# A change to a kernel

A Trainium2 kernel in raw Bass. Each change is traced through the code before it is run; then its result is given, and at the end why.

## The inputs

From the reference program:

~~~python
kernel_name = 'mk_seq_postln_d2_jaxref_r8_5e0c7b'
~~~

The reference program's inputs, by name, type and shape:

~~~text
L0_attn_x: float32 [4, 512, 256]
L0_attn_q_kernel: float32 [256, 256]
L0_attn_k_kernel: float32 [256, 64]
L0_attn_v_kernel: float32 [256, 64]
L0_attn_out_kernel: float32 [256, 256]
L0_ffn_w_gating: float32 [2, 256, 1024]
L0_ffn_w_linear: float32 [1024, 256]
L1_attn_Wq: float32 [256, 1024]
L1_attn_Wk: float32 [256, 1024]
L1_attn_Wv: float32 [256, 2048]
L1_attn_Wg: float32 [256, 2048]
L1_attn_Ws: float32 [256, 1024]
L1_attn_Wo: float32 [2048, 256]
L1_attn_g_norm_weight: float32 [128]
L1_ffn_SU_ug: float32 [256]
L1_ffn_SU_dp: float32 [1024]
L1_ffn_Wscale_ug: float32 [2048]
L1_ffn_Wscale_dp: float32 [256]
L1_ffn_W_up: float32 [1024, 256]
L1_ffn_W_gate: float32 [1024, 256]
L1_ffn_W_down: float32 [256, 1024]
~~~

## The kernel

This version passes the check below. Parts that the changes do not touch are left out, as marked.

~~~python
import numpy as np
import concourse.bass as bass
from concourse import mybir
from contextlib import ExitStack
BATCH, T, C = 4, 512, 256
TOK = 128
NCH = T // TOK
KT = C // 128
HEADS, KV, HD = 16, 4, 16
QK = C + KV * HD
QKV = C + 2 * KV * HD
FF = 1024
FT = FF // 128
H1, DK, DV = 16, 64, 128
PAIRS = H1 // 2
QKS, VG = 3 * 128, 4 * 128
LN_EPS, RMS_EPS, GNORM_EPS = 1e-5, 1e-6, 1e-5
CLAMP = 32.0
W_SCALE = 256.0
def build_program(nc, a, out):
    f32, f16, bf16, f8 = mybir.dt.float32, mybir.dt.float16, mybir.dt.bfloat16, mybir.dt.float8e4
    i32, u16 = mybir.dt.int32, mybir.dt.uint16
    MAGIC = 1.5 * 2.0 ** 20
    MAGIC_B16 = 1.5 * 2.0 ** 4
    ALU, ACT, AX = mybir.AluOpType, mybir.ActivationFunctionType, mybir.AxisListType
    ctx = ExitStack()
    with ctx:
        def sb(name, shape, dt=f32):
            return ctx.enter_context(nc.sbuf_tensor(name + "_sb", shape, dt))
        def sem(name):
            return ctx.enter_context(nc.semaphore(name))
# ... lines 32 to 48 left out
        A_WORDS, B_WORDS = 16384, 25650
# ... lines 50 to 52 left out
        def view(words, pattern=None, **kw):
            v = region_b[:, at[0]:at[0] + words]
            at[0] += words
            assert at[0] <= B_WORDS
            return v.rearrange(pattern, **kw) if pattern else v
        q4t = region_a[:, 0:8192].bitcast(f16).rearrange("p (b h t) -> p b h t", b=BATCH, h=8)
        kzt = region_a[:, 8192:16384].bitcast(f16).rearrange("p (b k z t) -> p b k z t", b=BATCH, k=KV, z=2)
# ... lines 60 to 70 left out
        ssq0 = view(8, "p (k c) -> p k c", k=2)
        var0 = view(8, "p (k c) -> p k c", k=2)
        rstd0 = view(8, "p (k c) -> p k c", k=2)
        v_all = view(BATCH * NCH * KV * 32, "p (b k c d) -> p b k c d", b=BATCH, k=KV, c=NCH)
        v_now = view(NCH * 32, "p (c d) -> p c d", c=NCH)
        prep_at = at[0]
        qkn = view(NCH * QK, "p (c n) -> p c n", c=NCH)
        rope_a = view(NCH * QK, "p (c n) -> p c n", c=NCH)
        rope_b = view(NCH * QK, "p (c n) -> p c n", c=NCH)
        q4 = view(NCH * HEADS * 64 // 2).bitcast(f16).rearrange("p (c h z d) -> p c h z d", c=NCH, h=HEADS, z=4)
        kz = view(NCH * KV * 256 // 2).bitcast(f16).rearrange("p (c k z d) -> p c k z d", c=NCH, k=KV, z=16)
        at[0] = prep_at
        probs = view(4 * 2 * T, "p (s z t) -> p s z t", s=4, z=2)
        enc_sb = view(T)
        rden = view(16)
        w_magic = view(1024)
        at[0] = phase2_at
        enc_now = view(NCH * C, "p (c n) -> p c n", c=NCH)
        enc_t = region_a[:, A_WORDS - KT * T:].rearrange("p (k t) -> p k t", k=KT)
# ... lines 90 to 101 left out
        W_PART = KT * PAIRS * (QKS + VG) // BATCH
# ... lines 103 to 139 left out
        def view_a(words, k=None):
            v = region_a[:, at_a[0]:at_a[0] + words]
            at_a[0] += words
            return v.rearrange("p (k n) -> p k n", k=k) if k else v
# ... lines 144 to 146 left out
        wd_raw = view_a(FT * C, FT)
        su_ug = view_a(KT)
        su_dp = view_a(FT)
        ws_ug = view_a(2 * FT)
        ws_dp = view_a(C)
        assert at_a[0] <= KT * PAIRS * (QKS + VG)
        ps = ctx.enter_context(nc.psum_tensor("ps", [128, 8, 512], f32))
        names = """consts_loaded w0_loaded ident_cast
            xt0_loaded qkv_done ssq_done var_done rstd_done v_copied qn_done ropeparts_done rope_done
            hi_done lo_done q4t_placed kz_placed q4t_copied kzt_copied pads_done kz_zeroed
            v_staged scores_done exp_done probs_free enc_copied enc_turned rden_done enc_done
            ff0_loaded w_magic_ready w_sum_ready w_raw_used enc_staged enc0_turned enc0_t_ready out0_done
            res_ready bn_ready moments_ready ln_var_ready ln_rstd_ready ln_ready
            x_magic_ready x_sum_ready x_b16_ready xb_turned xt_b16_ready gate0_done up0_done gate0_rounded up0_rounded gelu_ready hid_ready
            exp2_ready magic_ready hid_sum_ready hid_r_ready down0_done
            w1_loaded w1_scaled w1_hi_ready w1_split wo_loaded gnorm_folded xs_staged x_turned xt_ready xt_lo_ready
            q_done k_done s_done vg_done q_ready k_ready s_clipped e_ready vg_read gate_ready
            a_done a_masked k_turned e_turned ktok_ready etok_ready csum_ready cinv_ready
            dv_done dk_done statek_ready statev_ready ok_done okn_ready ok_turned top_ready shifted_ready
            pv_ready total_ready pv_turned pc_ready b_done b_masked o_done ssq1_ready total2_ready var1_ready
            gain_ready og_ready og_turned ot_ready wo_done
            w2_loaded wu_done wu_scaled wd_done wd_stage x4_staged x4_turned xt4_ready gate1_done up1_done silu_ready
            hid1_ready down1_done out_stored""".split()
        S = {n: sem(n) for n in names}
        (consts_loaded, w0_loaded, ident_cast, xt0_loaded, qkv_done, ssq_done, var_done, rstd_done, v_copied,
         qn_done, ropeparts_done, rope_done, hi_done, lo_done, q4t_placed, kz_placed, q4t_copied, kzt_copied,
         pads_done, kz_zeroed, v_staged, scores_done, exp_done, probs_free, enc_copied, enc_turned, rden_done,
         enc_done, ff0_loaded, w_magic_ready, w_sum_ready, w_raw_used, enc_staged, enc0_turned, enc0_t_ready,
         out0_done, res_ready, bn_ready, moments_ready, ln_var_ready, ln_rstd_ready, ln_ready, x_magic_ready,
         x_sum_ready, x_b16_ready, xb_turned, xt_b16_ready, gate0_done, up0_done, gate0_rounded, up0_rounded,
         gelu_ready, hid_ready, exp2_ready, magic_ready, hid_sum_ready, hid_r_ready, down0_done, w1_loaded,
         w1_scaled, w1_hi_ready, w1_split, wo_loaded, gnorm_folded, xs_staged, x_turned, xt_ready,
         xt_lo_ready, q_done, k_done, s_done, vg_done, q_ready, k_ready, s_clipped, e_ready, vg_read,
         gate_ready, a_done, a_masked, k_turned, e_turned, ktok_ready, etok_ready, csum_ready, cinv_ready,
         dv_done, dk_done, statek_ready, statev_ready, ok_done, okn_ready, ok_turned, top_ready,
         shifted_ready, pv_ready, total_ready, pv_turned, pc_ready, b_done, b_masked, o_done, ssq1_ready,
         total2_ready, var1_ready, gain_ready, og_ready, og_turned, ot_ready, wo_done, w2_loaded, wu_done,
         wu_scaled, wd_done, wd_stage, x4_staged, x4_turned, xt4_ready, gate1_done, up1_done, silu_ready,
         hid1_ready, down1_done, out_stored) = [S[n] for n in names]
        UNITS = BATCH * KV
        PAIRSTEPS = 2 * NCH
        PRIMED = (qkv_done, enc0_turned, x_turned, s_done, rope_done, kz_placed, hid_ready,
                  gate_ready, hid1_ready, rstd_done, hi_done, enc_turned, ln_ready, e_ready,
                  cinv_ready, pc_ready, total2_ready, var1_ready, kzt_copied, q4t_copied, enc_copied,
                  enc_done, xt_b16_ready, res_ready, up0_rounded, b_masked, ot_ready, og_ready)
        def primed(count):
            return count + 1
        TAIL, FRONT = 0, 1
        def ln_power(pool, n, s=TAIL):
            pool.wait_ge(ln_var_ready, n + 1)
            nc.gpsimd.tensor_tensor(ln_rstd[:, s], ln_var[:, s], half[:, 0:NCH], ALU.pow).then_inc(ln_rstd_ready, 1)
        def layer_norm_steps(dve, n, dst, s=TAIL):
            def statistics():
                dve.wait_ge(res_ready, primed(n + 1))
                for c in range(NCH):
                    last = nc.vector.bn_stats(bn[:, s, c, :], res[s][:, c, :])
                last.then_inc(bn_ready, 1)
            def variance():
                dve.wait_ge(bn_ready, n + 1)
                nc.vector.memset(wait_carrier[:, :], 0.0)
                for c in range(NCH):
                    last = nc.vector.bn_aggr(moments[:, s, c, :], bn[:, s, c, :])
                last.then_inc(moments_ready, 1)
                dve.wait_ge(moments_ready, n + 1)
                nc.vector.tensor_scalar(ln_var[:, s].unsqueeze(2), moments[:, s, :, 1:2], LN_EPS, None,
                                        ALU.add).then_inc(ln_var_ready, 1)
            def normalise():
                dve.wait_ge(ln_rstd_ready, n + 1)
                for c in range(NCH):
                    last = nc.vector.tensor_scalar(dst[:, c, :], res[s][:, c, :], moments[:, s, c, 0:1], ln_rstd[:, s, c:c + 1],
                                                   ALU.subtract, ALU.mult)
                last.then_inc(ln_ready, 1)
            return [statistics, variance, normalise]
        def layer_norm(dve, n, dst):
            for step in layer_norm_steps(dve, n, dst):
                step()
        def batch_of(tile, b):
            return tile[:, b] if isinstance(b, int) else tile[:, bass.ds(b, 1)].rearrange("p a c n -> p (a c) n")
        block = ctx.enter_context(nc.Block())
        @block.sync
        def _(sp):
            for dst, src in ((w_qkv, a["w_qkv"]), (ident[:, :], a["ident"]),
                             (cos_t, a["cos"]), (sin_t, a["sin"])):
                sp.dma_start(dst, src).then_inc(w0_loaded, 16)
            with sp.Fori(0, BATCH) as b:
                sp.wait_ge(qkv_done, primed(b * NCH))
                sp.dma_start(xt0, a["x_t"][b]).then_inc(xt0_loaded, 16)
            for dst, src in ((x[:, :, :, :], a["x"]), (mask[:, :], a["mask"]),
                             (w_out0, a["w_out0"]), (had[:, :, :], a["had"])):
                sp.dma_start(dst, src).then_inc(consts_loaded, 16)
            for n in range(3):
                if n:
                    sp.wait_ge(w_raw_used, 2 * n)
                sp.dma_start(w_raw, a["w_ff0"][n]).then_inc(ff0_loaded, 16)
            def stage_enc(b):
                sp.wait_ge(enc0_turned, primed(b))
                for k in range(KV):
                    sp.dma_start(enc_now[:, :, k * 64:(k + 1) * 64],
                                 enc_all[:, bass.ds(b * KV + k, 1)].rearrange("p k c n -> p (k c) n")).then_inc(enc_staged, 16)
            sp.wait_ge(enc_done, primed(UNITS))
            for b in range(BATCH):
                stage_enc(b)
                if b:
                    sp.wait_ge(w1_split, b)
                sp.dma_start(w1_raw, a["w_all"][b]).then_inc(w1_loaded, 16)
            sp.wait_ge(w1_split, BATCH)
            sp.dma_start(w_out1[:, :, :], a["w_out1"]).then_inc(wo_loaded, 16)
            sp.dma_start(gnorm[:, :], a["gnorm"]).then_inc(wo_loaded, 16)
            sp.wait_ge(ln_ready, primed(2 * BATCH))
            with sp.Fori(0, BATCH) as b:
                sp.wait_ge(x_turned, primed(b))
                sp.dma_start(xs[:, :, :].rearrange("p c n -> p (c n)"),
                             x[:, bass.ds(b, 1)].rearrange("p a c n -> p (a c n)")).then_inc(xs_staged, 16)
            sp.wait_ge(vg_done, BATCH * PAIRS * NCH)
            for dst, src in ((wu_raw, a["w_ug"]), (wd_raw, a["w_down"]), (su_ug, a["su_ug"]), (su_dp, a["su_dp"]),
                             (ws_ug, a["ws_ug"]), (ws_dp, a["ws_dp"])):
                sp.dma_start(dst, src).then_inc(w2_loaded, 16)
            def stage_x4(b):
                sp.dma_start(xs[:, :, :].rearrange("p c n -> p (c n)"),
                             x[:, bass.ds(b, 1)].rearrange("p a c n -> p (a c n)")).then_inc(x4_staged, 16)
            def store(b):
                sp.wait_ge(ln_ready, primed(3 * BATCH + b + 1))
                sp.dma_start(out[:, bass.ds(b, 1)], x[:, bass.ds(b, 1)]).then_inc(out_stored, 16)
            sp.wait_ge(x_turned, primed(BATCH))
            sp.wait_ge(ln_ready, primed(2 * BATCH + 1))
            stage_x4(0)
            sp.wait_ge(ln_ready, primed(3 * BATCH))
            with sp.Fori(0, BATCH - 1) as b:
                sp.wait_ge(x4_turned, b + 1)
                stage_x4(b + 1)
                store(b)
            store(BATCH - 1)
            sp.wait_ge(out_stored, 16 * BATCH)
        @block.gpsimd
        def _(pool):
# ... lines 282 to 301 left out
            def round_x(b):
                pool.wait_ge(x_magic_ready, 2 * b + 2)
                nc.gpsimd.tensor_tensor(x_sum, batch_of(x, b).rearrange("p c n -> p (c n)"), x_magic, ALU.add).then_inc(x_sum_ready, 1)
                pool.wait_ge(x_sum_ready, b + 1)
                nc.gpsimd.tensor_tensor(x_b16.rearrange("p c n -> p (c n)"), x_sum, x_magic,
                                        ALU.subtract).then_inc(x_b16_ready, 1)
            def split_low(b):
                pool.wait_ge(w1_hi_ready, b + 1)
                hi, lo = ((w[:, b * W_PART:(b + 1) * W_PART] if isinstance(b, int) else w[:, bass.ds(b * W_PART, W_PART)])
                          for w in (w_hi, w_lo))
                nc.gpsimd.tensor_tensor(lo, w1_raw, hi, ALU.subtract).then_inc(w1_split, 1)
            ln_power(pool, 0, FRONT)
            round_x(0)
# ... lines 315 to 324 left out
            ln_power(pool, 2 * BATCH - 1)
            pool.wait_ge(wo_loaded, 2 * 16)
            nc.gpsimd.tensor_scalar(w_out1[:, :, :], w_out1[:, :, :], gnorm[:, :], 0.5 / W_SCALE, ALU.mult,
                                    ALU.mult).then_inc(gnorm_folded, 1)
            pool.wait_ge(ln_ready, primed(2 * BATCH))
            nc.gpsimd.memset(qz[0], 0.0)
            nc.gpsimd.memset(qz[1], 0.0)
            nc.gpsimd.memset(pcz, 0.0).then_inc(pads_done, 1)
            with pool.Fori(0, BATCH) as b:
                def gain_power(it):
                    pool.wait_ge(var1_ready, primed(it + 1))
                    nc.gpsimd.tensor_tensor(gain, var1, half[:, :], ALU.pow).then_inc(gain_ready, 1)
                with pool.Fori(0, PAIRS) as p:
                    gain_power(b * PAIRS + p)
                ln_power(pool, 2 * BATCH + b)
            with pool.Fori(0, BATCH) as b:
                ln_power(pool, 3 * BATCH + b)
        @block.scalar
        def _(act):
            act.wait_ge(pads_done, 1)
            with act.Fori(0, BATCH) as b:
                for c in range(NCH):
                    act.wait_ge(qkv_done, primed(b * NCH + (c + 1)))
                    if c == 0:
                        act.wait_ge(rope_done, primed(b))
                    nc.scalar.activation(rope_b[:, c, 0:C], ps[:, c, 0:C], ACT.Square, accum_out=ssq0[:, 0, c:c + 1])
                    last = nc.scalar.activation(rope_b[:, c, C:QK], ps[:, c, C:QK], ACT.Square,
                                                accum_out=ssq0[:, 1, c:c + 1])
                    last.then_inc(ssq_done, 1)
                last = nc.scalar.copy(v_all[:, bass.ds(b, 1), :, :, 0:16].rearrange("p a k c d -> p c (a k) d"),
                                      ps[:, 0:4, QK:QKV].rearrange("p c (k d) -> p c k d", d=HD))
                last.then_inc(v_copied, 1)
                act.wait_ge(rope_done, primed(b + 1))
                act.wait_ge(kz_placed, primed(b * NCH))
                qv = rope_a[:, :, 0:C].rearrange("p c (h d) -> p c h d", d=HD)
                kv = rope_a[:, :, C:QK].rearrange("p c (k d) -> p c k d", d=HD)
                for z in (0, 1):
                    nc.scalar.copy(q4[:, :, :, z, :], qv)
                for z in (0, 2, 12, 14):
                    last = nc.scalar.copy(kz[:, :, :, z, :], kv)
                last.then_inc(hi_done, 1)
                for c in range(NCH):
                    act.wait_ge(q4t_placed, b * NCH + (c + 1))
                    nc.scalar.copy(q4t[:, bass.ds(b, 1), :, c * TOK:(c + 1) * TOK].rearrange("p a h t -> p (a h) t"),
                                   ps[:, 4 + c, :].bitcast(f16).rearrange("p (h t) -> p h t", h=8)).then_inc(q4t_copied, 1)
            with act.Fori(0, UNITS) as u:
                for k in range(PAIRSTEPS):
                    act.wait_ge(scores_done, u * PAIRSTEPS + (k + 1))
                    act.wait_ge(probs_free, u * NCH + (k // 2 + 1))
                    nc.scalar.activation(probs[:, k % 4], ps[:, 2 * (k % 2):2 * (k % 2) + 2, :], ACT.Exp).then_inc(exp_done, 1)
            def act_enc_t(b):
                act.wait_ge(enc0_turned, primed(b + 1))
                nc.scalar.copy(enc_t, ps[:, 0:2, :]).then_inc(enc0_t_ready, 1)
            def act_xt_b16(b):
                act.wait_ge(xb_turned, b + 1)
                nc.scalar.copy(xt_b16.rearrange("p k t -> p (k t)"), ps[:, 0, :].bitcast(bf16)).then_inc(xt_b16_ready, 1)
            def act_ffn0(b, more=True):
                for m in range(FT):
                    act.wait_ge(gate0_done, b * FT + (m + 1))
                    act.wait_ge(hid_ready, primed(b * FT + max(m - 1, 0)))
                    nc.scalar.copy(gate_b16[:, m % 2], ps[:, 4 + 2 * (m % 2), :]).then_inc(gate0_rounded, 1)
                    act.wait_ge(up0_done, b * FT + (m + 1))
                    nc.scalar.copy(up_b16[:, m % 2], ps[:, 5 + 2 * (m % 2), :]).then_inc(up0_rounded, 1)
                    act.wait_ge(gate0_rounded, b * FT + (m + 1))
                    nc.scalar.activation(gelu_g[:, m % 2], gate_b16[:, m % 2], ACT.Gelu_apprx_tanh).then_inc(gelu_ready, 1)
                    if m == 1 and more:
                        act_enc_t(b + 1)
                    if m == 3:
                        act.wait_ge(w1_loaded, b * 16 + 16)
                        nc.scalar.activation(w1_raw, w1_raw, ACT.Copy, scale=W_SCALE).then_inc(w1_scaled, 1)
                    if m == 5:
                        act.wait_ge(w1_scaled, b + 1)
                        nc.scalar.copy(w_hi[:, b * W_PART:(b + 1) * W_PART] if isinstance(b, int)
                                       else w_hi[:, bass.ds(b * W_PART, W_PART)], w1_raw).then_inc(w1_hi_ready, 1)
                if more:
                    act_xt_b16(b + 1)
# ... lines 401 to 404 left out
            act_ffn0(BATCH - 1, more=False)
            act.wait_ge(pads_done, 2)
            def act_turn_x(b):
                act.wait_ge(x_turned, primed(b + 1))
                nc.scalar.copy(xt_hi, ps[:, 0:2, :]).then_inc(xt_ready, 1)
            def act_project_steps(it, j):
                def queries():
                    act.wait_ge(q_done, it + 1)
                    nc.scalar.activation(qz[j][0:64, 0, :], ps[0:64, 0, :], ACT.Copy, scale=DK ** -0.5 / W_SCALE)
                    nc.scalar.activation(qz[j][64:128, 1, :], ps[64:128, 0, :], ACT.Copy,
                                         scale=DK ** -0.5 / W_SCALE).then_inc(q_ready, 1)
                def gates():
                    act.wait_ge(s_clipped, it + 1)
                    nc.scalar.activation(et[j], clipped, ACT.Exp, scale=1 / W_SCALE).then_inc(e_ready, 1)
                def values(c):
                    def f():
                        act.wait_ge(vg_done, it * NCH + (c + 1))
                        act.wait_ge(gate_ready, primed(it * NCH + max(c - 1, 0)))
                        nc.scalar.activation(v1[j][:, c, :], ps[:, c % 2, 0:256], ACT.Copy, scale=1 / W_SCALE)
                        nc.scalar.activation(tanh_g[:, c % 2], ps[:, c % 2, 256:512], ACT.Tanh,
                                             scale=0.5 / W_SCALE).then_inc(vg_read, 1)
                    return f
                return [queries, gates] + [values(c) for c in range(NCH)]
            def act_keep_o(it, p):
                act.wait_ge(og_turned, it + 1)
                for h in range(2):
                    last = nc.scalar.copy(ot[:, bass.ds(p * 2 + h, 1), :], ps[:, 1 + 4 * h:2 + 4 * h, :])
                last.then_inc(ot_ready, 1)
            def act_pair(it, p, nxt, before, turn_x=None):
# ... lines 434 to 451 left out
                for c in range(NCH):
                    for h in range(2):
                        last = nc.scalar.activation(og[:, c, h, :], ps[:, 6 + c // 2, ((c % 2) * 2 + h) * DV:((c % 2) * 2 + h + 1) * DV],
                                                    ACT.Square, accum_out=ssq1[:, 2 * c + h:2 * c + h + 1])
                last.then_inc(ssq1_ready, 1)
            def act_batch(b, more):
                it = b * PAIRS
# ... lines 459 to 472 left out
            def act_xt4(b):
                act.wait_ge(x4_turned, b + 1)
                nc.scalar.copy(xt4, ps[:, 0:2, :]).then_inc(xt4_ready, 1)
            def act_ffn1(b, more=True):
                for m in range(FT):
                    act.wait_ge(gate1_done, b * FT + (m + 1))
                    act.wait_ge(hid1_ready, primed(b * FT + max(m - 1, 0)))
                    nc.scalar.activation(silu_g[:, m % 2], ps[:, 4 + 2 * (m % 2), :], ACT.Silu,
                                         scale=ws_ug[:, FT + m:FT + m + 1]).then_inc(silu_ready, 1)
                if more:
                    act_xt4(b + 1)
# ... lines 484 to 488 left out
        def _(dve):
            dve.wait_ge(w0_loaded, 4 * 16)
            nc.vector.tensor_copy(ident16[:, :], ident[:, :])
            nc.vector.tensor_copy(identb[:, :], ident[:, :]).then_inc(ident_cast, 1)
            dve.wait_ge(pads_done, 1)
            qkn_h = qkn.rearrange("p c (h d) -> p c h d", d=HD)
            ra_h = rope_a.rearrange("p c (h d) -> p c h d", d=HD)
            rb_h = rope_b.rearrange("p c (h d) -> p c h d", d=HD)
            hs = HD // 2
            with dve.Fori(0, BATCH) as b:
                dve.wait_ge(ssq_done, b * NCH + NCH)
                dve.wait_ge(rstd_done, primed(b))
                nc.vector.tensor_scalar(var0[:, 0], ssq0[:, 0], 16.0 / C, 16.0 * RMS_EPS, ALU.mult, ALU.add)
                nc.vector.tensor_scalar(var0[:, 1], ssq0[:, 1], 1.0 / 64, RMS_EPS, ALU.mult,
                                        ALU.add).then_inc(var_done, 1)
                dve.wait_ge(rstd_done, primed(b + 1))
                dve.wait_ge(v_copied, b + 1)
                nc.vector.tensor_tensor(qkn[:, :, 0:C], ps[:, 0:4, 0:C],
                                        rstd0[:, 0].unsqueeze(2).to_broadcast([128, NCH, C]), ALU.mult)
                nc.vector.tensor_tensor(qkn[:, :, C:QK], ps[:, 0:4, C:QK],
                                        rstd0[:, 1].unsqueeze(2).to_broadcast([128, NCH, 64]),
                                        ALU.mult).then_inc(qn_done, 1)
                dve.wait_ge(qn_done, b + 1)
                dve.wait_ge(hi_done, primed(b))
                nc.vector.tensor_tensor(ra_h, qkn_h, cos_t.unsqueeze(2).to_broadcast([128, NCH, QK // HD, HD]), ALU.mult)
                nc.vector.tensor_tensor(rb_h[:, :, :, 0:hs], qkn_h[:, :, :, hs:HD],
                                        sin_t[:, :, 0:hs].unsqueeze(2).to_broadcast([128, NCH, QK // HD, hs]), ALU.mult)
                nc.vector.tensor_tensor(rb_h[:, :, :, hs:HD], qkn_h[:, :, :, 0:hs],
                                        sin_t[:, :, hs:HD].unsqueeze(2).to_broadcast([128, NCH, QK // HD, hs]),
                                        ALU.mult).then_inc(ropeparts_done, 1)
                dve.wait_ge(ropeparts_done, b + 1)
                nc.vector.tensor_tensor(rope_a, rope_a, rope_b, ALU.add).then_inc(rope_done, 1)
                dve.wait_ge(hi_done, primed(b + 1))
                qv = rope_a[:, :, 0:C].rearrange("p c (h d) -> p c h d", d=HD)
                kv = rope_a[:, :, C:QK].rearrange("p c (k d) -> p c k d", d=HD)
                for z in (2, 3):
                    nc.vector.tensor_tensor(q4[:, :, :, z, :], qv, q4[:, :, :, 0, :], ALU.subtract)
                for z in (1, 3, 13, 15):
                    last = nc.vector.tensor_tensor(kz[:, :, :, z, :], kv, kz[:, :, :, 0, :], ALU.subtract)
                last.then_inc(lo_done, 1)
                for c in range(NCH):
                    dve.wait_ge(kz_placed, primed(b * NCH + (c + 1)))
                    nc.vector.tensor_copy(kzt[:, bass.ds(b, 1), :, :, c * TOK:(c + 1) * TOK].rearrange("p a k z t -> p (a k z) t"),
                                          ps[:, c, :].bitcast(f16).rearrange("p (h t) -> p h t", h=8)).then_inc(kzt_copied, 1)
            def round_weights(n):
                dst = (w_ff0[:, 0, :], w_ff0[:, 1, :], w_lin0.rearrange("p k n -> p (k n)"))[n // 2]
                w = slice((n % 2) * 1024, (n % 2 + 1) * 1024)
                dve.wait_ge(ff0_loaded, 16 * (n // 2) + 16)
                if n:
                    dve.wait_ge(w_raw_used, n)
                nc.vector.tensor_scalar(w_magic.bitcast(i32), w_raw[:, w].bitcast(i32), 0x7F800000, None,
                                        ALU.bitwise_and).then_inc(w_magic_ready, 1)
                dve.wait_ge(w_magic_ready, 2 * n + 1)
                nc.vector.tensor_scalar(w_magic, w_magic, 2.0 ** -6, MAGIC, ALU.max, ALU.mult).then_inc(w_magic_ready, 1)
                dve.wait_ge(w_magic_ready, 2 * n + 2)
                nc.vector.tensor_tensor(w_sum, w_raw[:, w], w_magic, ALU.add).then_inc(w_sum_ready, 1)
                dve.wait_ge(w_sum_ready, n + 1)
                nc.vector.tensor_tensor(dst[:, w], w_sum, w_magic, ALU.subtract).then_inc(w_raw_used, 1)
            def dve_unit(u):
                dve.wait_ge(probs_free, u * NCH + (NCH + 2))
                dve.wait_ge(enc_turned, primed(u))
                nc.vector.tensor_copy(enc_sb, ps[:, 4, :]).then_inc(enc_copied, 1)
                dve.wait_ge(enc_turned, primed(u + 1))
                turned = ps[:, 5, :].rearrange("p (c g d) -> p c g d", c=NCH, g=4)
                nc.vector.reciprocal(rden.rearrange("p (c g) -> p c g", c=NCH).unsqueeze(3), turned[:, :, :, 16:17]).then_inc(rden_done, 1)
                dve.wait_ge(rden_done, u + 1)
                nc.vector.tensor_tensor((enc_all[:, u:u + 1] if isinstance(u, int) else enc_all[:, bass.ds(u, 1)])
                                        .rearrange("p a c (g d) -> p (a c g) d", g=4),
                                        turned[:, :, :, 0:16].rearrange("p c g d -> p (c g) d"),
                                        rden.unsqueeze(2).to_broadcast([128, 16, 16]), ALU.mult).then_inc(enc_done, 1)
            with dve.Fori(0, UNITS - 6) as u:
                dve_unit(u)
# ... lines 561 to 563 left out
            def front_steps(b, n, norms):
# ... lines 565 to 567 left out
                def residual():
                    dve.wait_ge(out0_done, b + 1)
                    dve.wait_ge(ln_ready, primed(norms))
                    nc.vector.tensor_tensor(res[FRONT], x_b, ps[:, 0:2, :].rearrange("p s (c n) -> p (s c) n", c=2),
                                            ALU.add).then_inc(res_ready, 1)
                def power_of_two():
                    dve.wait_ge(ln_ready, primed(n + 1))
                    nc.vector.tensor_scalar(x_magic.bitcast(i32), x_flat.bitcast(i32), 0x7F800000, None,
                                            ALU.bitwise_and).then_inc(x_magic_ready, 1)
                def magic_number():
                    dve.wait_ge(x_magic_ready, magic + 1)
                    nc.vector.tensor_scalar(x_magic, x_magic, 2.0 ** -6, MAGIC, ALU.max, ALU.mult).then_inc(x_magic_ready, 1)
                return [residual] + layer_norm_steps(dve, n, x_b, FRONT) + [power_of_two, magic_number]
            def tail_steps(b, n, norms):
                def residual():
                    dve.wait_ge(down0_done, b + 1)
                    dve.wait_ge(ln_ready, primed(norms))
                    nc.vector.tensor_tensor(res[TAIL], batch_of(x, b), ps[:, 2:4, :].rearrange("p s (c n) -> p (s c) n", c=2),
                                            ALU.add).then_inc(res_ready, 1)
                return [residual] + layer_norm_steps(dve, n, batch_of(x, b))
# ... lines 588 to 625 left out
            def dve_turn_x(b):
                dve.wait_ge(xt_ready, b + 1)
                nc.vector.tensor_tensor(xt_lo, ps[:, 0:2, :], xt_hi, ALU.subtract).then_inc(xt_lo_ready, 1)
            def dve_project_steps(it, j):
                def keys():
                    dve.wait_ge(k_done, it + 1)
                    nc.vector.tensor_scalar(kt_[j], ps[:, 1, :], 1 / W_SCALE, None, ALU.mult).then_inc(k_ready, 1)
                def clip():
                    dve.wait_ge(s_done, primed(it + 1))
                    dve.wait_ge(e_ready, primed(it))
                    nc.vector.tensor_scalar(clipped, ps[:, 0, :], CLAMP * W_SCALE, -CLAMP * W_SCALE, ALU.min, ALU.max).then_inc(s_clipped, 1)
                def gate(c):
                    def f():
                        dve.wait_ge(vg_read, it * NCH + (c + 1))
                        nc.vector.scalar_tensor_tensor(gs[j][:, c, :], tanh_g[:, c % 2], 1.0, ps[:, c % 2, 256:512],
                                                       ALU.add, ALU.mult).then_inc(gate_ready, 1)
                    return f
                return [keys, clip] + [gate(c) for c in range(NCH)]
            mask_all = mask[:, :].unsqueeze(1).to_broadcast([128, 2 * NCH, TOK])
            def running_sum(it, j):
                dve.wait_ge(e_ready, primed(it + 1))
                dve.wait_ge(cinv_ready, primed(it))
                nc.vector.tensor_tensor_scan(csum, et[j], et[j], 0.0, ALU.add, ALU.bypass).then_inc(csum_ready, 1)
                dve.wait_ge(csum_ready, it + 1)
                dve.wait_ge(pc_ready, primed(it))
                nc.vector.reciprocal(cinv, csum).then_inc(cinv_ready, 1)
# ... lines 652 to 752 left out
            nc.vector.tensor_copy(wd_a.rearrange("p k n -> p (k n)"),
                                  ps[:, 4:8, :].rearrange("p s n -> p (s n)")).then_inc(wd_stage, 1)
            def down_weight_steps():
                def butterfly(n, r, src, dst):
                    def f():
                        dve.wait_ge(wd_stage, n + 1)
                        sv, dv = (w.rearrange("p (a z r) n -> p a z (r n)", z=2, r=r) for w in (src, dst))
                        nc.vector.tensor_tensor(dv[:, :, 0], sv[:, :, 0], sv[:, :, 1], ALU.add)
                        nc.vector.tensor_tensor(dv[:, :, 1], sv[:, :, 0], sv[:, :, 1], ALU.subtract).then_inc(wd_stage, 1)
                    return f
                def scale_rows():
                    dve.wait_ge(wd_stage, 4)
                    nc.vector.scalar_tensor_tensor(wd_a, wd_b, FF ** -0.5, su_dp.unsqueeze(2).to_broadcast([128, FT, C]),
                                                   ALU.mult, ALU.mult).then_inc(wd_stage, 1)
                def scale_columns():
                    dve.wait_ge(wd_stage, 5)
                    nc.vector.tensor_tensor(w_dn, wd_a, ws_dp.unsqueeze(1).to_broadcast([128, FT, C]),
                                            ALU.mult).then_inc(wd_stage, 1)
                return [butterfly(0, 1, wd_a, wd_b), butterfly(1, 2, wd_b, wd_a), butterfly(2, 4, wd_a, wd_b),
                        scale_rows, scale_columns]
            def tail1_steps(b):
                def residual():
                    dve.wait_ge(down1_done, b + 1)
                    dve.wait_ge(ln_ready, primed(3 * BATCH + b))
                    nc.vector.tensor_tensor(res[TAIL], batch_of(x, b), ps[:, 2:4, :].rearrange("p s (c n) -> p (s c) n", c=2),
                                            ALU.add).then_inc(res_ready, 1)
                return [residual] + layer_norm_steps(dve, 3 * BATCH + b, batch_of(x, b))
            def dve_ffn1(b, between):
                for m in range(FT):
                    dve.wait_ge(silu_ready, b * FT + (m + 1))
                    dve.wait_ge(up1_done, b * FT + (m + 1))
                    nc.vector.scalar_tensor_tensor(hid1[:, m, :], ps[:, 5 + 2 * (m % 2), :], ws_ug[:, m:m + 1],
                                                   silu_g[:, m % 2], ALU.mult, ALU.mult).then_inc(hid1_ready, 1)
                    if m < len(between):
                        between[m]()
            dve_ffn1(0, down_weight_steps())
            with dve.Fori(1, BATCH) as b:
                dve_ffn1(b, tail1_steps(b - 1))
            for step in tail1_steps(BATCH - 1):
                step()
        @block.tensor
        def _(pe):
            pe.wait_ge(ident_cast, 1)
            pe.wait_ge(w0_loaded, 4 * 16)
            with pe.Fori(0, BATCH) as b:
                pe.wait_ge(xt0_loaded, b * 16 + 16)
                pe.wait_ge(kzt_copied, primed(b * NCH))
                for c in range(NCH):
                    for k in range(KT):
                        last = nc.tensor.matmul(ps[:, c, 0:QKV], xt0[:, k, c * TOK:(c + 1) * TOK], w_qkv[:, k, :],
                                                start=(k == 0), stop=(k == KT - 1))
                    last.then_inc(qkv_done, 1)
                pe.wait_ge(hi_done, primed(b + 1))
                pe.wait_ge(lo_done, b + 1)
                pe.wait_ge(q4t_copied, primed(b * NCH))
                q4p = q4.rearrange("p c (h a) z d -> p c h (a z d)", a=2)
                kzp = kz.rearrange("p c k (z w) d -> p c (k z) (w d)", z=2)
                for c in range(NCH):
                    for h in range(8):
                        last = nc.tensor.transpose(ps[:, 4 + c, :].bitcast(f16)[:, h * TOK:(h + 1) * TOK],
                                                   q4p[:, c, h, :], ident16[:, :])
                    last.then_inc(q4t_placed, 1)
                pe.wait_ge(v_copied, b + 1)
                for c in range(NCH):
                    for h in range(8):
                        last = nc.tensor.transpose(ps[:, c, :].bitcast(f16)[:, h * TOK:(h + 1) * TOK],
                                                   kzp[:, c, h, :], ident16[:, :])
                    last.then_inc(kz_placed, 1)
            pe.wait_ge(q4t_copied, primed(BATCH * NCH))
            pe.wait_ge(kzt_copied, primed(BATCH * NCH))
            q4f = q4t.rearrange("p b h t -> p (b h t)")
            kzf = kzt.rearrange("p b k z t -> p (b k z t)")
            def scores(u, k):
                sc, j = k // 2, k % 2
                for z in range(2):
                    last = nc.tensor.matmul(ps[:, 2 * (k % 2) + z, :], kzf[:, bass.ds(u * 1024 + (z * T + sc * TOK), TOK)],
                                            q4f[:, bass.ds(u * 1024 + j * T, T)], start=True, stop=True)
                last.then_inc(scores_done, 1)
            def turn_enc(u):
                pe.wait_ge(enc_copied, primed(u + 1))
                pe.wait_ge(enc_done, primed(u))
                for c in range(NCH):
                    last = nc.tensor.transpose(ps[:, 5, c * TOK:(c + 1) * TOK], enc_sb[:, c * TOK:(c + 1) * TOK], ident[:, :])
                last.then_inc(enc_turned, 1)
            def unit(u, before=True, more=True):
                for sc in range(NCH):
                    if sc < NCH - 1 or more:
                        nu, nk = (u, 2 * sc + 2) if sc < NCH - 1 else (u + 1, 0)
                        for k in (nk, nk + 1):
                            pe.wait_ge(exp_done, u * PAIRSTEPS + (2 * sc + 1 + k - nk))
                            scores(nu, k)
                    if sc == 0:
                        if before:
                            turn_enc(u - 1)
                        pe.wait_ge(v_staged, u + 1)
                    pe.wait_ge(exp_done, u * PAIRSTEPS + (2 * sc + 2))
                    for g in range(4):
                        last = nc.tensor.matmul(ps[32 * g:32 * g + 32, 4, :], v_now[:, sc, :],
                                                probs[:, 2 * (sc % 2) + g // 2, g % 2, :],
                                                start=(sc == 0), stop=(sc == NCH - 1))
                    last.then_inc(probs_free, 1)
            scores(0, 0)
            scores(0, 1)
# ... lines 856 to 860 left out
            pe.wait_ge(consts_loaded, 4 * 16)
            pe.wait_ge(w_raw_used, 6)
            def turn_enc_now(b):
                pe.wait_ge(enc_staged, b * (16 * KV) + 16 * KV)
                for k in range(KT):
                    for c in range(NCH):
                        last = nc.tensor.transpose(ps[:, k, c * TOK:(c + 1) * TOK], enc_now[:, c, k * 128:(k + 1) * 128],
                                                   ident[:, :])
                last.then_inc(enc0_turned, 1)
# ... lines 870 to 935 left out
            def columns_of(w, k, p, first, n):
                return w[:, bass.ds(p * (QKS + VG) + (k * PAIRS * (QKS + VG) + first), n)]
            def pe_project_steps(it, p, j, turned=False):
                def project(bank, n, free, done):
                    def f():
                        free()
                        for i, (k, w, xp) in enumerate(products):
                            last = nc.tensor.matmul(ps[:, bank, :], columns_of(w, k, p, n * 128, 128), xp[:, k, :],
                                                    start=(i == 0), stop=(i == len(products) - 1))
                        last.then_inc(done, 1)
                    return f
# ... lines 947 to 964 left out
            def turn_o(it):
                pe.wait_ge(og_ready, primed(it + 1))
                for h in range(2):
                    for c in range(NCH):
                        last = nc.tensor.transpose(ps[:, 1 + 4 * h, c * TOK:(c + 1) * TOK], og[:, c, h, :], ident[:, :])
                last.then_inc(og_turned, 1)
# ... lines 971 to 1053 left out
                def place(c, h):
                    return ps[:, 6 + c // 2, ((c % 2) * 2 + h) * DV:((c % 2) * 2 + h + 1) * DV]
# ... lines 1056 to 1115 left out
            def turn_x4(b):
                pe.wait_ge(x4_staged, b * 16 + 16)
                for k in range(KT):
                    for c in range(NCH):
                        last = nc.tensor.transpose(ps[:, k, c * TOK:(c + 1) * TOK], xs[:, c, k * 128:(k + 1) * 128], ident[:, :])
                last.then_inc(x4_turned, 1)
# ... lines 1122 to 1151 left out
def kernel(**inputs):
# ... lines 1153 to 1156 left out
    def rows(m):
        return np.ascontiguousarray(m.reshape(-1, 128, m.shape[-1]).transpose(1, 0, 2))
    def columns(v):
        return np.ascontiguousarray(v.reshape(-1, 128).T)
# ... lines 1161 to 1193 left out
    for n, v in a.items():
        v = np.ascontiguousarray(v)
        arrays[f"in_{n}"] = v
        views[n] = nc.dram_tensor(f"in_{n}", v.shape, mybir.dt.from_np(v.dtype), kind="ExternalInput").ap()
    out = nc.dram_tensor("out_x", (128, BATCH, NCH, C), mybir.dt.float32, kind="ExternalOutput").ap()
# ... lines 1199 to 1202 left out
~~~

## The check

Each version is built for the chip and then run in the instruction-level simulator with its race detector on. The run must end, and the outputs must be finite and agree with the reference within bounds. A version can fail by a data race, a semaphore race, a deadlock, NaN or inf, wrong values, a read of memory that it has not written, or a refusal by the build. The simulator fills memory that was never written with NaN and refuses most reads of bytes that still belong to an earlier tile. The race detector takes semaphore waits and drains, with what follows from them, as order. Queue order serves between TensorE's matmuls and transposes, except in the row-tile case below; on another engine it does not order a compute instruction's write after an earlier compute instruction's read, whatever the distance. It also counts as data races, when nothing orders them, two engines on one PSUM bank and 32-partition quadrant, reads included; two matmuls from different row tiles of one tiling mode into one bank and quadrant; and two Pool instructions in which different Q7 cores both read or both write the same 16 partitions, the cores being counted from each operand's start partition. A wait on an engine's compute instruction covers its earlier compute instructions. Most reads of SBUF or PSUM bytes last written under another tensor's name are refused, padding included.

## Change 1, to the kernel above

~~~diff
--- before.py
+++ after.py
@@ -77,6 +77,7 @@
         qkn = view(NCH * QK, "p (c n) -> p c n", c=NCH)
         rope_a = view(NCH * QK, "p (c n) -> p c n", c=NCH)
         rope_b = view(NCH * QK, "p (c n) -> p c n", c=NCH)
+        squares = view(NCH * QK // 2).bitcast(bf16).rearrange("p (c n) -> p c n", c=NCH)
         q4 = view(NCH * HEADS * 64 // 2).bitcast(f16).rearrange("p (c h z d) -> p c h z d", c=NCH, h=HEADS, z=4)
         kz = view(NCH * KV * 256 // 2).bitcast(f16).rearrange("p (c k z d) -> p c k z d", c=NCH, k=KV, z=16)
         at[0] = prep_at
@@ -153,7 +154,7 @@
         ps = ctx.enter_context(nc.psum_tensor("ps", [128, 8, 512], f32))
         names = """consts_loaded w0_loaded ident_cast
             xt0_loaded qkv_done ssq_done var_done rstd_done v_copied qn_done ropeparts_done rope_done
-            hi_done lo_done q4t_placed kz_placed q4t_copied kzt_copied pads_done kz_zeroed
+            hi_done copies_done lo_done q4t_placed kz_placed q4t_copied kzt_copied pads_done kz_zeroed
             v_staged scores_done exp_done probs_free enc_copied enc_turned rden_done enc_done
             ff0_loaded w_magic_ready w_sum_ready w_raw_used enc_staged enc0_turned enc0_t_ready out0_done
             res_ready bn_ready moments_ready ln_var_ready ln_rstd_ready ln_ready
@@ -169,23 +170,23 @@
             hid1_ready down1_done out_stored""".split()
         S = {n: sem(n) for n in names}
         (consts_loaded, w0_loaded, ident_cast, xt0_loaded, qkv_done, ssq_done, var_done, rstd_done, v_copied,
-         qn_done, ropeparts_done, rope_done, hi_done, lo_done, q4t_placed, kz_placed, q4t_copied, kzt_copied,
-         pads_done, kz_zeroed, v_staged, scores_done, exp_done, probs_free, enc_copied, enc_turned, rden_done,
-         enc_done, ff0_loaded, w_magic_ready, w_sum_ready, w_raw_used, enc_staged, enc0_turned, enc0_t_ready,
-         out0_done, res_ready, bn_ready, moments_ready, ln_var_ready, ln_rstd_ready, ln_ready, x_magic_ready,
-         x_sum_ready, x_b16_ready, xb_turned, xt_b16_ready, gate0_done, up0_done, gate0_rounded, up0_rounded,
-         gelu_ready, hid_ready, exp2_ready, magic_ready, hid_sum_ready, hid_r_ready, down0_done, w1_loaded,
-         w1_scaled, w1_hi_ready, w1_split, wo_loaded, gnorm_folded, xs_staged, x_turned, xt_ready,
-         xt_lo_ready, q_done, k_done, s_done, vg_done, q_ready, k_ready, s_clipped, e_ready, vg_read,
-         gate_ready, a_done, a_masked, k_turned, e_turned, ktok_ready, etok_ready, csum_ready, cinv_ready,
-         dv_done, dk_done, statek_ready, statev_ready, ok_done, okn_ready, ok_turned, top_ready,
-         shifted_ready, pv_ready, total_ready, pv_turned, pc_ready, b_done, b_masked, o_done, ssq1_ready,
-         total2_ready, var1_ready, gain_ready, og_ready, og_turned, ot_ready, wo_done, w2_loaded, wu_done,
-         wu_scaled, wd_done, wd_stage, x4_staged, x4_turned, xt4_ready, gate1_done, up1_done, silu_ready,
-         hid1_ready, down1_done, out_stored) = [S[n] for n in names]
+         qn_done, ropeparts_done, rope_done, hi_done, copies_done, lo_done, q4t_placed, kz_placed, q4t_copied,
+         kzt_copied, pads_done, kz_zeroed, v_staged, scores_done, exp_done, probs_free, enc_copied,
+         enc_turned, rden_done, enc_done, ff0_loaded, w_magic_ready, w_sum_ready, w_raw_used, enc_staged,
+         enc0_turned, enc0_t_ready, out0_done, res_ready, bn_ready, moments_ready, ln_var_ready,
+         ln_rstd_ready, ln_ready, x_magic_ready, x_sum_ready, x_b16_ready, xb_turned, xt_b16_ready,
+         gate0_done, up0_done, gate0_rounded, up0_rounded, gelu_ready, hid_ready, exp2_ready, magic_ready,
+         hid_sum_ready, hid_r_ready, down0_done, w1_loaded, w1_scaled, w1_hi_ready, w1_split, wo_loaded,
+         gnorm_folded, xs_staged, x_turned, xt_ready, xt_lo_ready, q_done, k_done, s_done, vg_done, q_ready,
+         k_ready, s_clipped, e_ready, vg_read, gate_ready, a_done, a_masked, k_turned, e_turned, ktok_ready,
+         etok_ready, csum_ready, cinv_ready, dv_done, dk_done, statek_ready, statev_ready, ok_done, okn_ready,
+         ok_turned, top_ready, shifted_ready, pv_ready, total_ready, pv_turned, pc_ready, b_done, b_masked,
+         o_done, ssq1_ready, total2_ready, var1_ready, gain_ready, og_ready, og_turned, ot_ready, wo_done,
+         w2_loaded, wu_done, wu_scaled, wd_done, wd_stage, x4_staged, x4_turned, xt4_ready, gate1_done,
+         up1_done, silu_ready, hid1_ready, down1_done, out_stored) = [S[n] for n in names]
         UNITS = BATCH * KV
         PAIRSTEPS = 2 * NCH
-        PRIMED = (qkv_done, enc0_turned, x_turned, s_done, rope_done, kz_placed, hid_ready,
+        PRIMED = (qkv_done, enc0_turned, x_turned, s_done, lo_done, copies_done, kz_placed, hid_ready,
                   gate_ready, hid1_ready, rstd_done, hi_done, enc_turned, ln_ready, e_ready,
                   cinv_ready, pc_ready, total2_ready, var1_ready, kzt_copied, q4t_copied, enc_copied,
                   enc_done, xt_b16_ready, res_ready, up0_rounded, b_masked, ot_ready, og_ready)
@@ -342,31 +343,37 @@
         @block.scalar
         def _(act):
             act.wait_ge(pads_done, 1)
-            with act.Fori(0, BATCH) as b:
+            def act_squares(b):
                 for c in range(NCH):
                     act.wait_ge(qkv_done, primed(b * NCH + (c + 1)))
-                    if c == 0:
-                        act.wait_ge(rope_done, primed(b))
-                    nc.scalar.activation(rope_b[:, c, 0:C], ps[:, c, 0:C], ACT.Square, accum_out=ssq0[:, 0, c:c + 1])
-                    last = nc.scalar.activation(rope_b[:, c, C:QK], ps[:, c, C:QK], ACT.Square,
+                    nc.scalar.activation(squares[:, c, 0:C], ps[:, c, 0:C], ACT.Square, accum_out=ssq0[:, 0, c:c + 1])
+                    last = nc.scalar.activation(squares[:, c, C:QK], ps[:, c, C:QK], ACT.Square,
                                                 accum_out=ssq0[:, 1, c:c + 1])
                     last.then_inc(ssq_done, 1)
                 last = nc.scalar.copy(v_all[:, bass.ds(b, 1), :, :, 0:16].rearrange("p a k c d -> p c (a k) d"),
                                       ps[:, 0:4, QK:QKV].rearrange("p c (k d) -> p c k d", d=HD))
                 last.then_inc(v_copied, 1)
-                act.wait_ge(rope_done, primed(b + 1))
+            def act_high_parts(b):
+                act.wait_ge(rope_done, b + 1)
                 act.wait_ge(kz_placed, primed(b * NCH))
                 qv = rope_a[:, :, 0:C].rearrange("p c (h d) -> p c h d", d=HD)
                 kv = rope_a[:, :, C:QK].rearrange("p c (k d) -> p c k d", d=HD)
-                for z in (0, 1):
-                    nc.scalar.copy(q4[:, :, :, z, :], qv)
-                for z in (0, 2, 12, 14):
+                nc.scalar.copy(q4[:, :, :, 0, :], qv)
+                nc.scalar.copy(kz[:, :, :, 0, :], kv).then_inc(hi_done, 1)
+                nc.scalar.copy(q4[:, :, :, 1, :], qv)
+                for z in (2, 12, 14):
                     last = nc.scalar.copy(kz[:, :, :, z, :], kv)
-                last.then_inc(hi_done, 1)
+                last.then_inc(copies_done, 1)
                 for c in range(NCH):
                     act.wait_ge(q4t_placed, b * NCH + (c + 1))
-                    nc.scalar.copy(q4t[:, bass.ds(b, 1), :, c * TOK:(c + 1) * TOK].rearrange("p a h t -> p (a h) t"),
+                    q4t_b = q4t[:, bass.ds(b, 1)]
+                    nc.scalar.copy(q4t_b[:, :, :, c * TOK:(c + 1) * TOK].rearrange("p a h t -> p (a h) t"),
                                    ps[:, 4 + c, :].bitcast(f16).rearrange("p (h t) -> p h t", h=8)).then_inc(q4t_copied, 1)
+            act_squares(0)
+            with act.Fori(0, BATCH - 1) as b:
+                act_squares(b + 1)
+                act_high_parts(b)
+            act_high_parts(BATCH - 1)
             with act.Fori(0, UNITS) as u:
                 for k in range(PAIRSTEPS):
                     act.wait_ge(scores_done, u * PAIRSTEPS + (k + 1))
@@ -495,12 +502,13 @@
             ra_h = rope_a.rearrange("p c (h d) -> p c h d", d=HD)
             rb_h = rope_b.rearrange("p c (h d) -> p c h d", d=HD)
             hs = HD // 2
-            with dve.Fori(0, BATCH) as b:
+            def variance0(b):
                 dve.wait_ge(ssq_done, b * NCH + NCH)
                 dve.wait_ge(rstd_done, primed(b))
                 nc.vector.tensor_scalar(var0[:, 0], ssq0[:, 0], 16.0 / C, 16.0 * RMS_EPS, ALU.mult, ALU.add)
                 nc.vector.tensor_scalar(var0[:, 1], ssq0[:, 1], 1.0 / 64, RMS_EPS, ALU.mult,
                                         ALU.add).then_inc(var_done, 1)
+            def norm_and_rotate(b):
                 dve.wait_ge(rstd_done, primed(b + 1))
                 dve.wait_ge(v_copied, b + 1)
                 nc.vector.tensor_tensor(qkn[:, :, 0:C], ps[:, 0:4, 0:C],
@@ -509,7 +517,8 @@
                                         rstd0[:, 1].unsqueeze(2).to_broadcast([128, NCH, 64]),
                                         ALU.mult).then_inc(qn_done, 1)
                 dve.wait_ge(qn_done, b + 1)
-                dve.wait_ge(hi_done, primed(b))
+                dve.wait_ge(lo_done, primed(b))
+                dve.wait_ge(copies_done, primed(b))
                 nc.vector.tensor_tensor(ra_h, qkn_h, cos_t.unsqueeze(2).to_broadcast([128, NCH, QK // HD, HD]), ALU.mult)
                 nc.vector.tensor_tensor(rb_h[:, :, :, 0:hs], qkn_h[:, :, :, hs:HD],
                                         sin_t[:, :, 0:hs].unsqueeze(2).to_broadcast([128, NCH, QK // HD, hs]), ALU.mult)
@@ -518,6 +527,7 @@
                                         ALU.mult).then_inc(ropeparts_done, 1)
                 dve.wait_ge(ropeparts_done, b + 1)
                 nc.vector.tensor_tensor(rope_a, rope_a, rope_b, ALU.add).then_inc(rope_done, 1)
+            def low_parts(b):
                 dve.wait_ge(hi_done, primed(b + 1))
                 qv = rope_a[:, :, 0:C].rearrange("p c (h d) -> p c h d", d=HD)
                 kv = rope_a[:, :, C:QK].rearrange("p c (k d) -> p c k d", d=HD)
@@ -526,10 +536,25 @@
                 for z in (1, 3, 13, 15):
                     last = nc.vector.tensor_tensor(kz[:, :, :, z, :], kv, kz[:, :, :, 0, :], ALU.subtract)
                 last.then_inc(lo_done, 1)
+            def keep_keys(b):
                 for c in range(NCH):
                     dve.wait_ge(kz_placed, primed(b * NCH + (c + 1)))
-                    nc.vector.tensor_copy(kzt[:, bass.ds(b, 1), :, :, c * TOK:(c + 1) * TOK].rearrange("p a k z t -> p (a k z) t"),
-                                          ps[:, c, :].bitcast(f16).rearrange("p (h t) -> p h t", h=8)).then_inc(kzt_copied, 1)
+                    kzt_b = kzt[:, bass.ds(b, 1)]
+                    nc.vector.tensor_copy(kzt_b[:, :, :, :, c * TOK:(c + 1) * TOK].rearrange("p a k z t -> p (a k z) t"),
+                                          ps[:, 4 + c, :].bitcast(f16).rearrange("p (h t) -> p h t", h=8)).then_inc(kzt_copied, 1)
+            variance0(0)
+            norm_and_rotate(0)
+            variance0(1)
+            low_parts(0)
+            with dve.Fori(1, BATCH - 1) as b:
+                norm_and_rotate(b)
+                keep_keys(b - 1)
+                variance0(b + 1)
+                low_parts(b)
+            norm_and_rotate(BATCH - 1)
+            keep_keys(BATCH - 2)
+            low_parts(BATCH - 1)
+            keep_keys(BATCH - 1)
             def round_weights(n):
                 dst = (w_ff0[:, 0, :], w_ff0[:, 1, :], w_lin0.rearrange("p k n -> p (k n)"))[n // 2]
                 w = slice((n % 2) * 1024, (n % 2 + 1) * 1024)
@@ -794,17 +819,17 @@
         def _(pe):
             pe.wait_ge(ident_cast, 1)
             pe.wait_ge(w0_loaded, 4 * 16)
-            with pe.Fori(0, BATCH) as b:
+            def project_qkv(b):
                 pe.wait_ge(xt0_loaded, b * 16 + 16)
-                pe.wait_ge(kzt_copied, primed(b * NCH))
                 for c in range(NCH):
                     for k in range(KT):
                         last = nc.tensor.matmul(ps[:, c, 0:QKV], xt0[:, k, c * TOK:(c + 1) * TOK], w_qkv[:, k, :],
                                                 start=(k == 0), stop=(k == KT - 1))
                     last.then_inc(qkv_done, 1)
-                pe.wait_ge(hi_done, primed(b + 1))
-                pe.wait_ge(lo_done, b + 1)
-                pe.wait_ge(q4t_copied, primed(b * NCH))
+            def turn_qk(b):
+                pe.wait_ge(copies_done, primed(b + 1))
+                pe.wait_ge(lo_done, primed(b + 1))
+                pe.wait_ge(kzt_copied, primed(b * NCH))
                 q4p = q4.rearrange("p c (h a) z d -> p c h (a z d)", a=2)
                 kzp = kz.rearrange("p c k (z w) d -> p c (k z) (w d)", z=2)
                 for c in range(NCH):
@@ -812,12 +837,19 @@
                         last = nc.tensor.transpose(ps[:, 4 + c, :].bitcast(f16)[:, h * TOK:(h + 1) * TOK],
                                                    q4p[:, c, h, :], ident16[:, :])
                     last.then_inc(q4t_placed, 1)
-                pe.wait_ge(v_copied, b + 1)
-                for c in range(NCH):
+                for c in range(NCH):
+                    pe.wait_ge(q4t_copied, primed(b * NCH + (c + 1)))
                     for h in range(8):
-                        last = nc.tensor.transpose(ps[:, c, :].bitcast(f16)[:, h * TOK:(h + 1) * TOK],
+                        last = nc.tensor.transpose(ps[:, 4 + c, :].bitcast(f16)[:, h * TOK:(h + 1) * TOK],
                                                    kzp[:, c, h, :], ident16[:, :])
                     last.then_inc(kz_placed, 1)
+            project_qkv(0)
+            with pe.Fori(0, BATCH - 1) as b:
+                pe.wait_ge(qn_done, b + 1)
+                pe.wait_ge(v_copied, b + 1)
+                project_qkv(b + 1)
+                turn_qk(b)
+            turn_qk(BATCH - 1)
             pe.wait_ge(q4t_copied, primed(BATCH * NCH))
             pe.wait_ge(kzt_copied, primed(BATCH * NCH))
             q4f = q4t.rearrange("p b h t -> p (b h t)")
~~~

### Trace

1. Hunks in order.
 - `squares` is a new bf16 view of 640 words in region_b; it pushes `q4` and `kz` up by 640.
 - `copies_done` is a new semaphore in `names` and in the unpacked tuple.
 - PRIMED loses `rope_done` and gains `lo_done` and `copies_done`.
 - ACT: squares go to `squares`, `act_squares` runs one batch ahead, the high parts are split into `hi_done` then `copies_done`, and `rope_done` waits are unprimed.
 - DVE: the loop is split into `variance0`, `norm_and_rotate`, `low_parts` and `keep_keys`; the key copy reads bank 4+c.
 - PE: `project_qkv(b+1)` runs before `turn_qk(b)`; key transposes go to banks 4-7; several waits are moved or removed.

2. Space and shape. `NCH * QK // 2` is 640 words, 1280 bf16, which is (4, 320). The prep stack after `prep_at` grows from 3*1280+2048+2048 = 7936 to 8576 words. The starting offset is in left-out lines, so no total can be formed; growth is 2560 bytes, inside a fixed region guarded by the `view` assert. ACT writes bf16 to SBUF, and `accum_out` is fp32 `ssq0`. The Trainium skill (ScalarE activation tables) says the accumulator adds the fp32 results, so the bf16 store does not round the sum.

3. Names. The printed tuple inserts `copies_done` right after `hi_done`, as `names` does, and keeps the rest in order. Every printed `rope_done` wait now uses `b + 1`, and every printed `lo_done` and `copies_done` wait uses `primed`. The priming instructions are left out, but ACT and DVE both wait `pads_done` at their start.

4. Does the removed `pe.wait_ge(kzt_copied, primed(b * NCH))` expose priming? It was PE's visible gate before its first `qkv_done`. PE now waits `xt0_loaded` >= 16 first. SP issues that load only after `qkv_done` >= primed(0) = 1, and PE cannot supply that 1, since it is itself behind the load. The priming increment therefore comes first. PE's other primed outputs of this phase, `kz_placed`, follow `copies_done` and `lo_done` >= 2, from engines that passed `pads_done`. Closed by the `xt0_loaded` chain.

5. First trips.
 - PE projects batch 0 into banks 0-3, `qkv_done` reaching 5. ACT squares give `ssq_done` 4 and `v_copied` 1.
 - DVE `variance0(0)` needs `ssq_done` 4 and `rstd_done` 1. `norm_and_rotate(0)` needs `rstd_done` 2, `v_copied` 1, `lo_done` 1, `copies_done` 1; it gives `qn_done` 1 and `rope_done` 1.
 - PE trip 0 needs `qn_done` 1 and `v_copied` 1, then projects batch 1, with SP's load behind `qkv_done` 5.
 - ACT squares batch 1, so `ssq_done` is 8 and `variance0(1)` runs. ACT `act_high_parts(0)` needs `rope_done` 1 and `kz_placed` 1; it gives `hi_done` 2 and `copies_done` 2.
 - DVE `low_parts(0)` gives `lo_done` 2. PE `turn_qk(0)` needs 2, 2 and `kzt_copied` 1. No circle here.

6. Middle trip.
 - DVE b=1: `norm_and_rotate(1)` needs `rstd_done` 3, from `variance0(1)`, `v_copied` 2, `lo_done` 2 and `copies_done` 2; `qn_done` is 2.
 - PE finishes `turn_qk(0)`; chunk c needs `q4t_copied` 2..5, which ACT gives from `q4t_placed` 1..4. `kz_placed` reaches 5.
 - `keep_keys(0)` brings `kzt_copied` to 5. PE projects batch 2, ACT squares it, `variance0(2)` gets `ssq_done` 12.
 - ACT `act_high_parts(1)` needs `rope_done` 2 and `kz_placed` 5; `low_parts(1)` gets `hi_done` 3. `turn_qk(1)` needs 3, 3 and `kzt_copied` 5, all available.

7. Last trip. DVE's loop is b = 1, 2. `norm_and_rotate(3)` needs `copies_done` 4 from ACT's trip b=2 and `lo_done` 4 from `low_parts(2)`. `keep_keys(2)` needs `kz_placed` 13, from `turn_qk(2)`, whose needs (`copies_done`, `lo_done` 4, `kzt_copied` 9) are met. Then `act_high_parts(3)` needs `kz_placed` 13, `low_parts(3)` `hi_done` 5, `turn_qk(3)` `kzt_copied` 13, and `keep_keys(3)` ends at 17 = primed(16). ACT ends `q4t_copied` at 17. No deadlock.

8. Banks 0-3. Does `project_qkv(b+1)` overwrite unread sums? Readers are ACT squares and the v copy, behind `v_copied` b+1, and DVE's two normalising ops, behind `qn_done` b+1. Both waits precede the projection. DVE reads only after `v_copied`, so ACT and DVE do not meet in a bank.

9. Banks 4-7 now serve twice. Query transposes into 4+c follow `kzt_copied` primed(4b), so the last DVE reads are over. Key transposes into 4+c follow `q4t_copied` primed(4b+c+1), so ACT's copy of that bank is over. DVE reads 4+c after `kz_placed` for c, while PE is in a later bank. ACT's next copy there follows PE's wait for all keys. The innermost runs are 128 fp16 elements, even and word-aligned, as a 2-byte transpose wants.

10. SBUF write after read.
 - `ssq0`, ACT b+1 over DVE's read b: `qn_done` b+1, then PE, then `qkv_done`.
 - `var0`: DVE waits `rstd_done` primed(b), Pool having read it. `rstd0`: Pool's left-out code is fed by `var_done`, issued after the normalising reads and covering them.
 - `qkn`: the preceding `ropeparts_done` wait covers DVE's reads.
 - `rope_a`: `copies_done` covers ACT's reads and `lo_done` DVE's own. `rope_b`: DVE's add raised `rope_done`, ACT waited on it, and `copies_done` comes back.
 - `squares`: batch b+1 follows batch b through `ssq_done`, `qn_done` and `qkv_done`.

11. `q4` and `kz`. `low_parts` reads plane 0 while ACT writes planes q4 1 and kz 2, 12, 14; DVE writes q4 2, 3 and kz 1, 3, 13, 15. All are disjoint. ACT rewrites plane 0 only after `kz_placed` of the previous batch, which PE reached after `lo_done`; DVE's planes follow through `hi_done`. PE waits both `copies_done` and `lo_done`, so it reads complete planes. Zero pads are made through the same names in left-out Pool lines.

12. Next phase. `scores` writes banks 0-3 after `q4t_copied` 17 and `kzt_copied` 17, which cover ACT's and DVE's earlier reads there. `probs` spans words 0-4096 of the overlay and `enc_sb` 4096-4608, over `squares` and the start of `q4`. ACT's `probs` follow `scores_done`; DVE's `enc_sb` follows `probs_free`, hence `exp_done`. `w_magic` moves over `q4` only after those. Where `w_raw` and `w_out0` sit is left out.

13. Weighing. The riskiest new access is the projection of b+1 into banks 0-3 while batch b is still being processed; `pe.wait_ge(qn_done, b + 1)` with the `v_copied` wait closes it. The priming question is closed by SP's `qkv_done` wait. Residual doubt lies in the hidden layout and the priming lines. The forecast is a pass.

Verdict before the run: it passes the check (chance of passing: 87 in 100).

### Result

The version passed the check.

## Why change 1 passed

A near version failed with a data race:

~~~text
RaceCondition: Single-core race (core 0)
WRITE(region_b_sb) without proper synchronization with prior op READ(region_b_sb) which is Activation instruction #21, but this WRITE is only synchronized with Activation instructions through #20.
Prior Instruction I-417 : ACT TensorCopy out=[dt.float16@region_b_sb_set+38720:[[51300, 128], [64, 64], [1, 16]]] in=[dt.float32@region_b_sb_set+16152:[[25650, 128], [320, 4], [1, 256]]] 
[cut]
~~~

From that version to this one:

~~~diff
--- before.py
+++ after.py
@@ -187,5 +187,5 @@
         UNITS = BATCH * KV
         PAIRSTEPS = 2 * NCH
-        PRIMED = (qkv_done, enc0_turned, x_turned, s_done, lo_done, kz_placed, hid_ready,
+        PRIMED = (qkv_done, enc0_turned, x_turned, s_done, lo_done, copies_done, kz_placed, hid_ready,
                   gate_ready, hid1_ready, rstd_done, hi_done, enc_turned, ln_ready, e_ready,
                   cinv_ready, pc_ready, total2_ready, var1_ready, kzt_copied, q4t_copied, enc_copied,
@@ -519,4 +519,5 @@
                 dve.wait_ge(qn_done, b + 1)
                 dve.wait_ge(lo_done, primed(b))
+                dve.wait_ge(copies_done, primed(b))
                 nc.vector.tensor_tensor(ra_h, qkn_h, cos_t.unsqueeze(2).to_broadcast([128, NCH, QK // HD, HD]), ALU.mult)
                 nc.vector.tensor_tensor(rb_h[:, :, :, 0:hs], qkn_h[:, :, :, hs:HD],
@@ -827,5 +828,5 @@
                     last.then_inc(qkv_done, 1)
             def turn_qk(b):
-                pe.wait_ge(copies_done, b + 1)
+                pe.wait_ge(copies_done, primed(b + 1))
                 pe.wait_ge(lo_done, primed(b + 1))
                 pe.wait_ge(kzt_copied, primed(b * NCH))
~~~

The weak place is the overwrite of `rope_a` in the next batch. ACT now signals twice: `hi_done` after plane 0 of `q4` and `kz`, and `copies_done` after four further copies that still read `rope_a`. `low_parts` waits only for `hi_done`, so `lo_done` says nothing about those four. `dve.wait_ge(copies_done, primed(b))`, ahead of the `ra_h` multiply, covers them.

The near version lacked that wait. Its message names an ACT read at float32 offset 16152, with steps 320 and 1, which is `rope_a[:, :, 0:C]`. From 16152 the views put `q4` at float16 offset 38704, so the output at 38720 is plane 1: `nc.scalar.copy(q4[:, :, :, 1, :], qv)`, the first copy after the `hi_done` increment. The write was ordered only through #20, likely the plane-0 `kz` copy, against #21. The writer is cut off; it is likely the `ra_h` multiply.

In the kernel before the change `hi_done` followed all the copies, and DVE waited for it at `primed(b)`. The PRIMED entry lets the first trip's wait for 1 pass, and PE's count becomes `primed(b + 1)` to match.

The deciding rule is the checker's: a write needs a wait that covers the earlier read by another engine. The message shows it applied, and the Trainium skill (architecture overview) says engines synchronise only through semaphores.

On a chip. No chip run of this version is shown, and a pass in the simulator leaves that open.

The trace in hindsight. The forecast was right. Step 10 decided it: "`copies_done` covers ACT's reads and `lo_done` DVE's own" names two waits, and the near version lacked the first of them. Step 13 ranked the projection into banks 0-3 as riskiest, while the near run failed on `rope_a`.

The counts recompute: 640 words for `squares`, 8576 for the prep stack, `kzt_copied` ending at 17.

Steps 3, 4, 10, 11 and 12 rested partly on left-out lines: the priming, Pool's power, the zero pads and the hidden layout. The pass settles these for the simulator. The near message's offset 16152 puts `prep_at` at word 14872, so the stack ends at 23448, below 25650.

To carry over. When one completion signal is split into an early and a late one, check every later overwrite of the shared source: a wait that follows only from the early signal does not cover reads issued after it. A new wait with a primed count also needs its semaphore primed and its other waits raised by one.
